# Final residual add and output store in the FFN block: separate completion semaphore for the last token tile

A Trainium2 kernel in raw Bass, reviewed for correctness before it was run.

## The reference

~~~python
import numpy as np
import jax
import jax.numpy as jnp
def _softmax(x, axis=-1):
    return jax.nn.softmax(x, axis=axis)
def _gelu(x):
    return jax.nn.gelu(x, approximate=True)
def _silu(x):
    return jax.nn.silu(x)
def _sigmoid(x):
    return jax.nn.sigmoid(x)
def _layernorm(x, axis=-1, eps=1e-05):
    m = jnp.mean(x, axis=axis, keepdims=True)
    v = jnp.var(x, axis=axis, keepdims=True)
    return (x - m) / jnp.sqrt(v + eps)
def _scatter_add(tgt, idx, src, axis=0):
    return tgt.at[idx].add(src)
def _segment_sum(src, seg, n):
    return jax.ops.segment_sum(src, seg, n)
kernel_name = 'mk_recurrent_d1_jaxref_r8_c43bff'
def setup_inputs(seed: int=0):
    np.random.seed(seed)
    _w = jnp.asarray
    def _L0_attn_setup():
        import jax, jax.numpy as jnp
        import numpy as np
        HIDDEN = 512
        HEAD_DIM = 128
        N_Q_HEADS = 32
        N_KV_HEADS = 8
        SLIDING_WINDOW = 128
        ROPE_THETA = 10000.0
        BATCH, SEQ = (1, 256)
        def _rope(t, pos):
            d = t.shape[-1]
            half = d // 2
            inv_freq = ROPE_THETA ** (-jnp.arange(half, dtype=jnp.float32) / half)
            ang = pos[:, None].astype(jnp.float32) * inv_freq[None, :]
            cos = jnp.cos(ang)[None, :, None, :]
            sin = jnp.sin(ang)[None, :, None, :]
            t1, t2 = (t[..., :half], t[..., half:])
            return jnp.concatenate([t1 * cos - t2 * sin, t1 * sin + t2 * cos], axis=-1)
        key = jax.random.key(seed)
        ks = jax.random.split(key, 5)
        w_scale = HIDDEN ** (-0.5)
        return {'x': jax.random.normal(ks[0], (BATCH, SEQ, HIDDEN), jnp.float32), 'wq': jax.random.normal(ks[1], (HIDDEN, N_Q_HEADS * HEAD_DIM), jnp.float32) * w_scale, 'wk': jax.random.normal(ks[2], (HIDDEN, N_KV_HEADS * HEAD_DIM), jnp.float32) * w_scale, 'wv': jax.random.normal(ks[3], (HIDDEN, N_KV_HEADS * HEAD_DIM), jnp.float32) * w_scale, 'wo': jax.random.normal(ks[4], (N_Q_HEADS * HEAD_DIM, HIDDEN), jnp.float32) * w_scale}
    _L0_attn_in = _L0_attn_setup()
    def _L0_ffn_setup():
        import jax, jax.numpy as jnp
        import numpy as np
        GROUP_SIZE = 128
        def dequantize(imatrix, scales, zeros, group_size, out_dtype):
            rs = jnp.repeat(scales, group_size, axis=0)
            rz = jnp.repeat(zeros, group_size, axis=0)
            return ((imatrix.astype(rs.dtype) - rz.astype(rs.dtype)) * rs).astype(out_dtype)
        key = jax.random.key(seed)
        ks = jax.random.split(key, 10)
        H, I, G = (512, 1792, GROUP_SIZE)
        B, S = (4, 256)
        x = jax.random.normal(ks[0], (B, S, H), dtype=jnp.float32)
        gate_w = jax.random.randint(ks[1], (H, I), 0, 16, dtype=jnp.int32)
        gate_z = jax.random.randint(ks[2], (H // G, I), 0, 16, dtype=jnp.int32)
        gate_s = jax.random.uniform(ks[3], (H // G, I), dtype=jnp.float32) * 0.01
        up_w = jax.random.randint(ks[4], (H, I), 0, 16, dtype=jnp.int32)
        up_z = jax.random.randint(ks[5], (H // G, I), 0, 16, dtype=jnp.int32)
        up_s = jax.random.uniform(ks[6], (H // G, I), dtype=jnp.float32) * 0.01
        down_w = jax.random.randint(ks[7], (I, H), 0, 16, dtype=jnp.int32)
        down_z = jax.random.randint(ks[8], (I // G, H), 0, 16, dtype=jnp.int32)
        down_s = jax.random.uniform(ks[9], (I // G, H), dtype=jnp.float32) * 0.01
        return {'x': x, 'gate_w': gate_w, 'gate_z': gate_z, 'gate_s': gate_s, 'up_w': up_w, 'up_z': up_z, 'up_s': up_s, 'down_w': down_w, 'down_z': down_z, 'down_s': down_s}
    _L0_ffn_in = _L0_ffn_setup()
    _d = {'L0_attn_x': _L0_attn_in['x'], 'L0_attn_wq': _L0_attn_in['wq'], 'L0_attn_wk': _L0_attn_in['wk'], 'L0_attn_wv': _L0_attn_in['wv'], 'L0_attn_wo': _L0_attn_in['wo'], 'L0_ffn_gate_w': _L0_ffn_in['gate_w'], 'L0_ffn_gate_z': _L0_ffn_in['gate_z'], 'L0_ffn_gate_s': _L0_ffn_in['gate_s'], 'L0_ffn_up_w': _L0_ffn_in['up_w'], 'L0_ffn_up_z': _L0_ffn_in['up_z'], 'L0_ffn_up_s': _L0_ffn_in['up_s'], 'L0_ffn_down_w': _L0_ffn_in['down_w'], 'L0_ffn_down_z': _L0_ffn_in['down_z'], 'L0_ffn_down_s': _L0_ffn_in['down_s']}
    _x0 = _d['L0_attn_x']
    _d['L0_attn_x'] = jax.random.normal(jax.random.fold_in(jax.random.key(seed), 1), (2, 512, 512), dtype=_x0.dtype)
    del _x0
    return _d
def reference(L0_attn_x, L0_attn_wq, L0_attn_wk, L0_attn_wv, L0_attn_wo, L0_ffn_gate_w, L0_ffn_gate_z, L0_ffn_gate_s, L0_ffn_up_w, L0_ffn_up_z, L0_ffn_up_s, L0_ffn_down_w, L0_ffn_down_z, L0_ffn_down_s):
    def _L0_attn_ref(x, wq, wk, wv, wo):
        import jax, jax.numpy as jnp
        import numpy as np
        HIDDEN = 512
        HEAD_DIM = 128
        N_Q_HEADS = 32
        N_KV_HEADS = 8
        SLIDING_WINDOW = 128
        ROPE_THETA = 10000.0
        BATCH, SEQ = (1, 256)
        def _rope(t, pos):
            d = t.shape[-1]
            half = d // 2
            inv_freq = ROPE_THETA ** (-jnp.arange(half, dtype=jnp.float32) / half)
            ang = pos[:, None].astype(jnp.float32) * inv_freq[None, :]
            cos = jnp.cos(ang)[None, :, None, :]
            sin = jnp.sin(ang)[None, :, None, :]
            t1, t2 = (t[..., :half], t[..., half:])
            return jnp.concatenate([t1 * cos - t2 * sin, t1 * sin + t2 * cos], axis=-1)
        B, S, _ = x.shape
        G = N_Q_HEADS // N_KV_HEADS
        sm_scale = HEAD_DIM ** (-0.5)
        q = (x @ wq).reshape(B, S, N_Q_HEADS, HEAD_DIM)
        k = (x @ wk).reshape(B, S, N_KV_HEADS, HEAD_DIM)
        v = (x @ wv).reshape(B, S, N_KV_HEADS, HEAD_DIM)
        pos = jnp.arange(S)
        q = _rope(q, pos)
        k = _rope(k, pos)
        qg = q.reshape(B, S, N_KV_HEADS, G, HEAD_DIM)
        scores = jnp.einsum('bqhgd,bshd->bhgqs', qg, k) * sm_scale
        i = pos[:, None]
        j = pos[None, :]
        allowed = (j <= i) & (j > i - SLIDING_WINDOW)
        neg = jnp.finfo(scores.dtype).min
        scores = jnp.where(allowed[None, None, None], scores, neg)
        attn = jax.nn.softmax(scores, axis=-1)
        out = jnp.einsum('bhgqs,bshd->bqhgd', attn, v).reshape(B, S, N_Q_HEADS * HEAD_DIM)
        return out @ wo
    def _L0_ffn_ref(x, gate_w, gate_z, gate_s, up_w, up_z, up_s, down_w, down_z, down_s):
        import jax, jax.numpy as jnp
        import numpy as np
        GROUP_SIZE = 128
        def dequantize(imatrix, scales, zeros, group_size, out_dtype):
            rs = jnp.repeat(scales, group_size, axis=0)
            rz = jnp.repeat(zeros, group_size, axis=0)
            return ((imatrix.astype(rs.dtype) - rz.astype(rs.dtype)) * rs).astype(out_dtype)
        dt = x.dtype
        gate_proj = dequantize(gate_w, gate_s, gate_z, GROUP_SIZE, dt)
        up_proj = dequantize(up_w, up_s, up_z, GROUP_SIZE, dt)
        down_proj = dequantize(down_w, down_s, down_z, GROUP_SIZE, dt)
        gate = jax.nn.silu(jnp.dot(x, gate_proj))
        up = jnp.dot(x, up_proj)
        return jnp.dot(gate * up, down_proj)
    x = L0_attn_x
    xn = _layernorm(x, axis=-1)
    s = _L0_attn_ref(xn, L0_attn_wq, L0_attn_wk, L0_attn_wv, L0_attn_wo)
    g = _silu(_L0_ffn_ref(xn, L0_ffn_gate_w, L0_ffn_gate_z, L0_ffn_gate_s, L0_ffn_up_w, L0_ffn_up_z, L0_ffn_up_s, L0_ffn_down_w, L0_ffn_down_z, L0_ffn_down_s))
    x = x + s * g
    return x
_drawn_inputs = setup_inputs
def setup_inputs(seed=0):
    import zlib
    import numpy as np
    out = dict(_drawn_inputs(seed))
    spreads = {}
    factors = {}
    for name, (base, spread) in spreads.items():
        noise = np.random.default_rng([zlib.crc32(name.encode()), seed]).standard_normal(out[name].shape)
        drawn = base * np.exp(spread * noise) if base else spread * noise
        out[name] = jnp.asarray(drawn.astype(out[name].dtype))
    for name, factor in factors.items():
        out[name] = (out[name] * factor).astype(out[name].dtype)
    return out
~~~

## The kernel before

This version passed the check below.

Parts that the change does not touch are left out, as marked.

~~~python
from contextlib import ExitStack
import numpy as np
import concourse.bass as bass
from concourse import mybir
F32 = mybir.dt.float32
F32R = mybir.dt.float32r
I32 = mybir.dt.int32
ALU = mybir.AluOpType
ACT = mybir.ActivationFunctionType
P = 128
BATCH, SEQ, HID = 2, 512, 512
TOK = BATCH * SEQ
KT = HID // P
TT = TOK // P
QB = SEQ // P
NKV, GQ = 8, 4
INTER = 1792
NI = INTER // P
PAIRS = NI // 2
EPS = 1e-5
MASKED = -3.0e38
def wait(eng, sem, count):
    if isinstance(count, int) and count <= 0:
        return
    eng.wait_ge(sem, count)
def three_passes(pe, out, stat, mov, first, last):
    pe.matmul(out, stat[1], mov[0], start=first, stop=False)
    pe.matmul(out, stat[0], mov[1], start=False, stop=False)
    return pe.matmul(out, stat[0], mov[0], start=False, stop=last)
class Shared:
    WORK = 11
    ROPE_AT = 9
    RING, DQ = 3, 2
    def __init__(self, nc, ctx):
        sb = lambda name, shape, dt=F32: ctx.enter_context(nc.sbuf_tensor(name, shape, dt))
        sem = lambda name: ctx.enter_context(nc.semaphore(name))
        self.ident = sb("ident_sb", [P, P])
        self.xt_hi = sb("xt_hi", [P, KT, TOK], F32R)
        self.xt_lo = sb("xt_lo", [P, KT, TOK], F32R)
        self.y = sb("y", [P, TT, HID])
        self.work = sb("work", [P, self.WORK, 512])
        self.w_hi = sb("w_hi", [P, 6, KT, P], F32R)
        self.w_lo = sb("w_lo", [P, 6, KT, P], F32R)
        self.ps = ctx.enter_context(nc.psum_tensor("ps", [P, 8, 512], F32))
        self.raw_in = [sem(f"ffn_raw_in{s}") for s in range(self.RING)]
        self.zero_off = sem("zero_off")
        self.scaled = sem("scaled")
        self.w_hi_done = sem("ffn_w_hi_done")
        self.w_split = sem("ffn_w_split")
        self.gu_ready = sem("gu_ready")
    def raw(self, s):
        w, z, sc = (self.work[:, 3 * s + i, :] for i in range(3))
        return w.bitcast(I32), z.bitcast(I32), sc
    def dq(self, q):
        return self.work[:, 3 * self.RING + q, :]
    def gate_up(self, pe, e, kind):
        ii, hf = ORDER[e]
        s, cols = FfnWeights.slot_of(kind, ii), slice(hf * 512, (hf + 1) * 512)
        for k in range(KT):
            last = three_passes(pe, self.ps[:, 2 * (e % 2) + kind, :], (self.w_hi[:, s, k, :], self.w_lo[:, s, k, :]),
                                (self.xt_hi[:, k, cols], self.xt_lo[:, k, cols]), k == 0, k == KT - 1)
        last.then_inc(self.gu_ready, 1)
GATE, UP, DOWN = 0, 1, 2
ORDER = [(0, 0), (0, 1), (1, 0), (1, 1)]
FIRST = [(GATE, 0), (UP, 0)]
IN_BODY = [(GATE, 1, 0), (UP, 1, 0), (DOWN, 0, 0), (GATE, 0, 1), (UP, 0, 1), (DOWN, 1, 0)]
IN_LAST = [(GATE, 1, 0), (UP, 1, 0), (DOWN, 0, 0), (DOWN, 1, 0)]
BESIDE = [(0,), (1,), (2, 3), (4, 5)]
BESIDE_LAST = [(0,), (1,), (2,), (3,)]
EARLY = 2
ZEROED = 4
class FfnWeights:
    def __init__(self, sh, weights):
        self.sh, self.weights = sh, weights
    @staticmethod
    def slot_of(kind, ii):
        return 4 + ii if kind == DOWN else 2 * ii + kind
    @staticmethod
    def index(n, at):
        return n * 6 + (2 + at)
    @staticmethod
    def piece(at):
        return FIRST[at + 2] if at < 0 else IN_BODY[at][:2]
    @staticmethod
    def ring_slot(at):
        return (2 + at) % Shared.RING
    def load(self, eng, n, at, kind, ii, pair):
        sh, s = self.sh, self.ring_slot(at)
        gate_w, gate_z, gate_s, up_w, up_z, up_s, down_w, down_z, down_s = self.weights
        to_w, to_z, to_s = sh.raw(s)
        wait(eng, sh.w_split, self.index(n, at) - sh.RING + 1)
        cols = bass.ds(pair * (2 * P) + ii * P, P)
        if kind == DOWN:
            row = bass.ds(pair * 2 + ii, 1)
            spread = lambda t: t[row, :].rearrange("a c -> (a c)").partition_broadcast(P)
            eng.dma_start(to_w, down_w[cols, :]).then_inc(sh.raw_in[s], 16)
            eng.dma_start(to_z, spread(down_z)).then_inc(sh.raw_in[s], 16)
            eng.dma_start(to_s, spread(down_s)).then_inc(sh.raw_in[s], 16)
        else:
            w, z, sc = (gate_w, gate_z, gate_s) if kind == GATE else (up_w, up_z, up_s)
            cut = lambda t: t.rearrange("p (k c) -> p k c", k=KT)
            eng.dma_start(cut(to_w), w[:, cols].rearrange("(k p) c -> p k c", p=P)).then_inc(sh.raw_in[s], 16)
            eng.dma_start(cut(to_z), z[:, cols].partition_broadcast(P)).then_inc(sh.raw_in[s], 16)
            eng.dma_start(cut(to_s), sc[:, cols].partition_broadcast(P)).then_inc(sh.raw_in[s], 16)
    def dequantise(self, dve, n, at):
        sh, s, q = self.sh, self.ring_slot(at), at % Shared.DQ
        k = self.index(n, at)
        w, z, sc = sh.raw(s)
        dve.wait_ge(sh.raw_in[s], (n * 2 + ((2 + at) // sh.RING + 1)) * 48)
        wait(dve, sh.w_split, k - sh.DQ + 1)
        dve.tensor_tensor(sh.dq(q), w, z, ALU.subtract).then_inc(sh.zero_off, 1)
        dve.wait_ge(sh.zero_off, k + 1)
        dve.tensor_tensor(sh.dq(q), sh.dq(q), sc, ALU.mult).then_inc(sh.scaled, 1)
    def target(self, kind, ii):
        flat = lambda w: w[:, self.slot_of(kind, ii), :, :].rearrange("p k c -> p (k c)")
        return flat(self.sh.w_hi), flat(self.sh.w_lo)
    def hi(self, act, n, at, kind, ii):
        act.wait_ge(self.sh.scaled, self.index(n, at) + 1)
        act.activation(self.target(kind, ii)[0], self.sh.dq(at % Shared.DQ), ACT.Copy).then_inc(self.sh.w_hi_done, 1)
    def lo(self, pool, n, at, kind, ii):
        hi, lo = self.target(kind, ii)
        pool.wait_ge(self.sh.w_hi_done, self.index(n, at) + 1)
        pool.tensor_tensor(lo, self.sh.dq(at % Shared.DQ), hi.bitcast(F32), ALU.subtract).then_inc(self.sh.w_split, 1)
def ffn_block(nc, sh, fw, x, out):
    gu_ready = sh.gu_ready
    with ExitStack() as ctx:
        sb = lambda name, shape, dt=F32: ctx.enter_context(nc.sbuf_tensor(name, shape, dt))
        sem = lambda name: ctx.enter_context(nc.semaphore(name))
        sil = sb("sil", [P, 2, 512])
        mid = sb("mid", [P, 2, 512])
        mid_hi = sb("mid_hi", [P, 2, TOK], F32R)
        mid_lo = sb("mid_lo", [P, 2, TOK], F32R)
        acc = sb("ffn_acc", [P, TT, HID])
        res = sb("res", [P, TT, HID])
        ps = sh.ps
        ps_down = ps[:, 4:8, :]
        gate_of = lambda t: ps[:, t % 4, :]
        silu_done = sem("silu_done")
        mid_done = sem("mid_done")
        mid_hi_done = sem("mid_hi_done")
        mid_split = sem("mid_split")
        down_ready = sem("down_ready")
        acc_done = sem("acc_done")
        res_in = sem("res_in")
        gate_done = sem("gate_done")
        gated = sem("gated")
        joined = sem("joined")
        stored = sem("stored")
        block = ctx.enter_context(nc.Block())
        def pieces(n, last, e):
            if last:
                return [(at, *IN_LAST[at]) for at in BESIDE_LAST[e]]
            return [(at, *IN_BODY[at]) for at in BESIDE[e] if not (first(n) and at < EARLY)]
        def first(n):
            return isinstance(n, int) and n == 0
        def over_pairs(eng, body):
            body(0, False)
            with eng.Fori(1, PAIRS - 1) as n:
                body(n, False)
            body(PAIRS - 1, True)
        @block.sync
        def _(sp):
            def body(n, last):
                for e in range(4):
                    for at, kind, ii, ahead in pieces(n, last, e):
                        fw.load(sp, n, at, kind, ii, n + ahead if ahead else n)
            over_pairs(sp, body)
            sp.dma_start(res[:, :, :], x.rearrange("(t p) h -> p t h", p=P)).then_inc(res_in, 16)
            for t in range(TT):
                sp.wait_ge(joined, t + 1)
                sp.dma_start(out[t * P:(t + 1) * P, :], res[:, t, :]).then_inc(stored, 16)
            sp.wait_ge(stored, 16 * TT)
        @block.tensor
        def _(pe):
            def gate_up(n, e):
                ii = ORDER[e][0]
                for kind in (GATE, UP):
                    wait(pe, sh.w_split, (fw.index(n, kind) if ii else fw.index(n, kind - 3)) + 1)
                    if kind == GATE:
                        wait(pe, silu_done, n * 4 + (e - 1))
                    else:
                        wait(pe, mid_done, n * 4 + (e - 1))
                    sh.gate_up(pe, e, kind)
            def down(after, t, last=False):
                pe.wait_ge(mid_split, after * 4 + (-1 if t < TT // 2 else 0))
                pe.wait_ge(sh.w_split, fw.index(after, -3 if last else -1) + 1)
                pe.wait_ge(acc_done, after * TT + (ZEROED - TT + t - 4 + 1))
                for ii in range(2):
                    done = three_passes(pe, ps_down[:, t % 4, :],
                                        (mid_hi[:, ii, t * P:(t + 1) * P], mid_lo[:, ii, t * P:(t + 1) * P]),
                                        fw.target(DOWN, ii), ii == 0, ii == 1)
                done.then_inc(down_ready, 1)
            def body(n, last):
                for e in range(2 if first(n) else 0, 4):
                    gate_up(n, e)
                    if e < 2:
                        for t in range(4 * e, 4 * e + 4):
                            down(n, t)
            over_pairs(pe, body)
            for t in range(TT):
                down(PAIRS, t, True)
        @block.scalar
        def _(act):
            def silu(n, e):
                act.wait_ge(gu_ready, n * 8 + (2 * e + 1))
                wait(act, mid_done, n * 4 + (e - 1))
                act.activation(sil[:, e % 2, :], ps[:, 2 * (e % 2) + GATE, :], ACT.Silu).then_inc(silu_done, 1)
            def hi_of_mid(n, e):
                ii, hf = ORDER[e]
                act.wait_ge(mid_done, n * 4 + (e + 1))
                if e < 2 and not first(n):
                    act.wait_ge(down_ready, n * TT - (TT - 4 * (e + 1)))
                act.activation(mid_hi[:, ii, hf * 512:(hf + 1) * 512], mid[:, e % 2, :], ACT.Copy).then_inc(mid_hi_done, 1)
            def body(n, last):
                for e in range(4):
                    split = pieces(n, last, e)
                    for at, kind, ii, _ahead in split[:1]:
                        fw.hi(act, n, at, kind, ii)
                    silu(n, e)
                    for at, kind, ii, _ahead in split[1:]:
                        fw.hi(act, n, at, kind, ii)
                    hi_of_mid(n, e)
            over_pairs(act, body)
            for t in range(TT):
                act.wait_ge(acc_done, ZEROED + TT * (PAIRS - 1) + t + 1)
                wait(act, gated, t - 3)
                act.activation(gate_of(t), acc[:, t, :], ACT.Silu).then_inc(gate_done, 1)
        @block.gpsimd
        def _(pool):
            def split_mid(n, e):
                ii, hf = ORDER[e]
                pool.wait_ge(mid_hi_done, n * 4 + (e + 1))
                cols = slice(hf * 512, (hf + 1) * 512)
                pool.tensor_tensor(mid_lo[:, ii, cols], mid[:, e % 2, :], mid_hi[:, ii, cols].bitcast(F32),
                                   ALU.subtract).then_inc(mid_split, 1)
            def body(n, last):
                for e in range(4):
                    for at, kind, ii, _ahead in pieces(n, last, e):
                        fw.lo(pool, n, at, kind, ii)
                    split_mid(n, e)
            for t in range(0, TT, TT // ZEROED):
                pool.memset(acc[:, t:t + TT // ZEROED, :], 0.0).then_inc(acc_done, 1)
            over_pairs(pool, body)
            for t in range(TT - 1):
                if t == 0:
                    pool.wait_ge(res_in, 16)
                pool.wait_ge(gated, t + 1)
                pool.tensor_tensor(res[:, t, :], acc[:, t, :], res[:, t, :], ALU.add).then_inc(joined, 1)
        @block.vector
        def _(dve):
            def middle(n, e):
                dve.wait_ge(gu_ready, n * 8 + (2 * e + 2))
                dve.wait_ge(silu_done, n * 4 + (e + 1))
                wait(dve, mid_split, n * 4 + (e - 1))
                dve.tensor_tensor(mid[:, e % 2, :], sil[:, e % 2, :], ps[:, 2 * (e % 2) + UP, :], ALU.mult).then_inc(mid_done, 1)
            def accumulate(after, t):
                dve.wait_ge(down_ready, after * TT + (t + 1 - TT))
                dve.tensor_tensor(acc[:, t, :], ps_down[:, t % 4, :], acc[:, t, :], ALU.add).then_inc(acc_done, 1)
            def gate(t):
                dve.wait_ge(gate_done, t + 1)
                dve.tensor_tensor(acc[:, t, :], gate_of(t), sh.y[:, t, :], ALU.mult).then_inc(gated, 1)
            def body(n, last):
                for e in range(4):
                    for at, _kind, _ii, _ahead in pieces(n, last, e):
                        fw.dequantise(dve, n, at)
                    middle(n, e)
                    if e < 2 and not first(n):
                        for t in range(4 * e, 4 * e + 4):
                            accumulate(n, t)
            dve.wait_ge(acc_done, ZEROED)
            over_pairs(dve, body)
            for t in range(TT):
                accumulate(PAIRS, t)
                if t >= 1:
                    gate(t - 1)
            gate(TT - 1)
            dve.wait_ge(gated, TT)
            dve.wait_ge(joined, TT - 1)
            dve.tensor_tensor(res[:, TT - 1, :], acc[:, TT - 1, :], res[:, TT - 1, :], ALU.add).then_inc(joined, 1)
def attention_block(nc, sh, fw, x, wq, wk, wv, wo, cos_in, sin_in, causal_in, keep_in, ident_in):
    K_, Q_, V_, WO_ = 0, 1, 5, 6
    NPIECE = 10
    RING = 5
    UNITS = NKV * BATCH
    ident, xt_hi, xt_lo, y, w_hi, w_lo = sh.ident, sh.xt_hi, sh.xt_lo, sh.y, sh.w_hi, sh.w_lo
    raw = [sh.work[:, s, :] for s in range(RING)]
    roped = sh.work[:, Shared.ROPE_AT:Shared.ROPE_AT + 2, :]
    xin = y
    PROJ = 7
    TURN = 6
    with ExitStack() as ctx:
        sb = lambda name, shape, dt=F32: ctx.enter_context(nc.sbuf_tensor(name, shape, dt))
        sem = lambda name: ctx.enter_context(nc.semaphore(name))
        q_hi = sb("q_hi", [P, 2, GQ, SEQ], F32R)
        q_lo = sb("q_lo", [P, 2, GQ, SEQ], F32R)
        v_t = sb("v_t", [P, SEQ])
        v_hi = sb("v_hi", [P, 2, QB, P], F32R)
        v_lo = sb("v_lo", [P, 2, QB, P], F32R)
        probs = sb("probs", [P, GQ, P])
        o_hi = sb("o_hi", [P, 2, GQ, P], F32R)
        o_lo = sb("o_lo", [P, 2, GQ, P], F32R)
        k_hi = sb("k_hi", [P, 2, SEQ], F32R)
        k_lo = sb("k_lo", [P, 2, SEQ], F32R)
        pt_hi = sb("pt_hi", [P, 2, GQ * P], F32R)
        pt_lo = sb("pt_lo", [P, 2, GQ * P], F32R)
        wo_hi = sb("wo_hi", [P, 2 * GQ * HID], F32R)
        wo_lo = sb("wo_lo", [P, 2 * GQ * HID], F32R)
        cos = sb("cos", [P, SEQ])
        sin = sb("sin", [P, SEQ])
        kept = sb("kept", [P, 2, GQ * P])
        causal = sb("causal_sb", [P, P])
        keep = sb("keep_sb", [P, 2, P])
        neg_max = sb("neg_max", [P, GQ])
        total = sb("total", [P, GQ])
        waited = sb("waited", [P, 1])
        preload = sb("preload", [P, 2])
        inv = sb("inv", [P, GQ])
        stats = sb("stats", [P, TT, 6])
        mv = sb("mv", [P, TT, 2])
        var, root, r0, r2, corr, rstd = (sb(name, [P, TT]) for name in ("var", "root", "r0", "r2", "corr", "rstd"))
        ps = sh.ps
        ps_proj = ps[:, 0:3, :]
        ps_pt = ps[:, 3, :]
        ps_score = ps[:, 4:6, :].rearrange("p a (h w c) -> p (a h) w c", h=2, w=2)
        ps_o = ps[:, 6, :]
        ps_y = ps[:, 7, :]
        x_in = [sem(f"x_in{t}") for t in range(TT)]
        ident_ld = sem("ident_ld")
        stat_done = sem("stat_done")
        var_done = sem("var_done")
        root_done = sem("root_done")
        newton = sem("newton")
        xn_done = sem("xn_done")
        turned = sem("turned")
        xt_hi_done = sem("xt_hi_done")
        xt_done = sem("xt_done")
        y_zeroed = sem("y_zeroed")
        table_in = sem("table_in")
        raw_in = [sem(f"att_raw_in{s}") for s in range(RING)]
        w_hi_done = sem("w_hi_done")
        w_split = sem("w_split")
        proj_ready = sem("proj_ready")
        proj_drained = sem("proj_drained")
        v_hi_done = sem("v_hi_done")
        sin_done = sem("sin_done")
        cos_done = sem("cos_done")
        rope_hi = sem("rope_hi")
        rope_split = sem("rope_split")
        scores_ready = sem("scores_ready")
        folded = sem("folded")
        max_done = sem("max_done")
        exp_done = sem("exp_done")
        inv_done = sem("inv_done")
        probs_ready = sem("probs_ready")
        pt_ready = sem("pt_ready")
        kept_done = sem("kept_done")
        pt_hi_done = sem("pt_hi_done")
        pt_split = sem("pt_split")
        o_ready = sem("o_ready")
        o_hi_done = sem("o_hi_done")
        o_split = sem("o_split")
        y_ready = sem("y_ready")
        y_added = sem("y_added")
        block = ctx.enter_context(nc.Block())
        def over_heads(eng, body):
            body(0, False)
            with eng.Fori(1, NKV - 1) as g:
                body(g, False)
            body(NKV - 1, True)
        def windows(j):
            return range(0 if j else 1, 2)
        def parts(unit, j):
            return unit * (2 * QB - 1) + (2 * j - 1 if j else 0)
        def load_weight(eng, g, p):
            s = p % RING
            wait(eng, w_split, g * NPIECE + (p - RING + 1))
            if p >= WO_:
                src = wo[bass.ds(g * (GQ * P) + (p - WO_) * P, P), :]
                dst = raw[s][:, :]
            else:
                w, col = (wk, g * P) if p == K_ else (wv, g * P) if p == V_ else (wq, g * (GQ * P) + (p - Q_) * P)
                src = w[:, bass.ds(col, P)].rearrange("(k p) c -> p k c", p=P)
                dst = raw[s][:, :].rearrange("p (k c) -> p k c", k=KT)
            eng.dma_start(dst, src).then_inc(raw_in[s], 16)
        def split_target(g, p):
            if p < WO_:
                flat = lambda w: w[:, p, :, :].rearrange("p k c -> p (k c)")
                return flat(w_hi), flat(w_lo)
            half = (g & 1) * (GQ * HID)
            at = bass.ds(half + (p - WO_) * HID, HID)
            return wo_hi[:, at], wo_lo[:, at]
        def weight_hi(act, g, p):
            act.wait_ge(raw_in[p % RING], g * 32 + (p // RING + 1) * 16)
            act.activation(split_target(g, p)[0], raw[p % RING][:, :], ACT.Copy).then_inc(w_hi_done, 1)
        def weight_lo(pool, g, p):
            pool.wait_ge(w_hi_done, g * NPIECE + (p + 1))
            hi, lo = split_target(g, p)
            pool.tensor_tensor(lo, raw[p % RING][:, :], hi.bitcast(F32), ALU.subtract).then_inc(w_split, 1)
        SPLIT_AT = {(0, 0): (0,), (0, 1): (1,), (0, 2): (2,), (0, 3): (3, 4), (1, 0): (5,), (1, 1): (6,),
                    (1, 2): (7, 8), (1, 3): (9,)}
        FFN_AT = {(0, 3): (-2,), (1, 0): (-1,), (1, 1): (0,), (1, 2): (1,)}
        BEFORE, AFTER = (1, 3, 5), (2, 4, None)
        BANK = ((0, 1, 2, 0, 1, 2, 0), (1, 2, 0, 1, 2, 0, 1))
        FREE = ((-1, 0, -2), (-2, -1, 0))
        bank = lambda b, k: ps_proj[:, BANK[b][k], :]
        GROUP = TT // 2
        @block.sync
        def _(sp):
            def load_x(tiles):
                for t in tiles:
                    sp.dma_start(xin[:, t, :], x[t * P:(t + 1) * P, :]).then_inc(x_in[t], 16)
            load_x(range(0, GROUP, 2))
            for p in range(2):
                load_weight(sp, 0, p)
            load_x(range(GROUP, TT, 2))
            sp.dma_start(cos[:, :], cos_in).then_inc(table_in, 16)
            sp.dma_start(sin[:, :], sin_in).then_inc(table_in, 16)
            sp.dma_start(causal[:, :], causal_in).then_inc(table_in, 16)
            sp.dma_start(keep[:, :, :], keep_in).then_inc(table_in, 16)
            for p in range(2, NPIECE):
                load_weight(sp, 0, p)
            def body(g, last):
                if not last:
                    for p in range(NPIECE):
                        load_weight(sp, g + 1, p)
            over_heads(sp, body)
            sp.wait_ge(w_split, NKV * NPIECE)
            for at in range(-2, EARLY):
                fw.load(sp, 0, at, *fw.piece(at), 0)
        @block.tensor
        def _(pe):
            def project(g, unit, b, k):
                wait(pe, w_split, g * NPIECE + (k + 1))
                wait(pe, proj_drained, unit * PROJ + (k - 2 if k >= 3 else FREE[b][k]))
                for t in range(KT):
                    cols = slice(b * SEQ, (b + 1) * SEQ)
                    last = three_passes(pe, bank(b, k), (w_hi[:, k, t, :], w_lo[:, k, t, :]),
                                        (xt_hi[:, t, cols], xt_lo[:, t, cols]), t == 0, t == KT - 1)
                last.then_inc(proj_ready, 1)
            def turn_v(unit, b):
                pe.wait_ge(proj_drained, unit * PROJ + TURN)
                for t in range(QB):
                    last = pe.transpose(bank(b, TURN)[:, t * P:(t + 1) * P], v_t[:, t * P:(t + 1) * P], ident[:, :])
                last.then_inc(proj_ready, 1)
            def scores(n, unit, b, j, heads=range(GQ)):
                wait(pe, exp_done, n * GQ)
                w0 = windows(j)[0]
                for h in heads:
                    wait(pe, rope_split, unit * 5 + (h + 2))
                    q = [t[:, b, h, j * P:(j + 1) * P] for t in (q_hi, q_lo)]
                    k = [t[:, b, (j - 1 + w0) * P:(j + 1) * P] for t in (k_hi, k_lo)]
                    last = three_passes(pe, ps_score[:, h, w0:2, :].rearrange("p w c -> p (w c)"), q, k, True, True)
                    if h == GQ - 1:
                        last.then_inc(scores_ready, 1)
            def turn_probs(n):
                for h in range(GQ):
                    pe.wait_ge(probs_ready, n * GQ + (h + 1))
                    last = pe.transpose(ps_pt[:, h * P:(h + 1) * P], probs[:, h, :], ident[:, :])
                last.then_inc(pt_ready, 1)
            def weigh_values(n, unit, b, j):
                pe.wait_ge(proj_drained, unit * PROJ + PROJ)
                wait(pe, o_split, n)
                for i, w in enumerate(windows(j)):
                    pe.wait_ge(pt_split, parts(unit, j) + (i + 1))
                    v = [t[:, b, j - 1 + w, :] for t in (v_hi, v_lo)]
                    last = three_passes(pe, ps_o[:, :], v, (pt_hi[:, w, :], pt_lo[:, w, :]), i == 0, w == 1)
                last.then_inc(o_ready, 1)
            def project_out(g, b, j):
                if (b, j) == (0, 0):
                    if isinstance(g, int) and g == 0:
                        return
                    owner = g + 1
                else:
                    owner = g
                    wait(pe, w_split, g * NPIECE + NPIECE)
                n = g * 8 + (4 * b + j)
                pe.wait_ge(o_split, n)
                wait(pe, y_added, n - 1)
                par = (j - 1) % 2
# ... lines 480 to 508 left out
            def body(g, last):
                for b in range(2):
                    unit = g * 2 + b
                    ahead = not (last and b == 1)
                    gn, un, bn = (g, g * 2 + 1, 1) if b == 0 else (g + 1, g * 2 + 2, 0)
                    for j in range(QB):
                        n = g * 8 + (4 * b + j)
# ... lines 516 to 537 left out
        def _(act):
            def rope_target(b, i):
                return (k_hi[:, b, :], k_lo[:, b, :]) if i == 0 else (q_hi[:, b, i - 1, :], q_lo[:, b, i - 1, :])
            def hi_of_roped(unit, b, i):
                act.wait_ge(proj_drained, unit * PROJ + (i + 1))
# ... lines 543 to 599 left out
            def body(g, last):
                for b in range(2):
                    ahead = not (last and b == 1)
                    unit = g * 2 + b
                    un, bn = (g * 2 + 1, 1) if b == 0 else (g * 2 + 2, 0)
                    for j in range(QB):
                        n = g * 8 + (4 * b + j)
# ... lines 607 to 624 left out
                        if not last:
                            for p in SPLIT_AT[b, j]:
                                if p < WO_:
                                    act.wait_ge(proj_ready, (g * 2 + 1) * PROJ + (p + 1))
                                else:
                                    wait(act, y_ready, g * 8)
                                weight_hi(act, g + 1, p)
# ... lines 632 to 634 left out
        def _(pool):
            def lo_of_roped(unit, b, i):
                pool.wait_ge(rope_hi, unit * 5 + (i + 1))
                hi, lo = (k_hi[:, b, :], k_lo[:, b, :]) if i == 0 else (q_hi[:, b, i - 1, :], q_lo[:, b, i - 1, :])
                pool.tensor_tensor(lo, roped[:, (5 * b + i) % 2, :], hi.bitcast(F32), ALU.subtract).then_inc(rope_split, 1)
            def lo_of_probs(unit, j):
# ... lines 641 to 653 left out
            def body(g, last):
                for b in range(2):
                    ahead = not (last and b == 1)
                    unit = g * 2 + b
                    un, bn = (g * 2 + 1, 1) if b == 0 else (g * 2 + 2, 0)
                    for j in range(QB):
                        lo_of_probs(unit, j)
# ... lines 661 to 674 left out
        def _(dve):
# ... lines 676 to 682 left out
            def variance(group):
                c = slice(group * GROUP, (group + 1) * GROUP)
                dve.wait_ge(var_done, GROUP * (group + 1) + group)
                dve.tensor_scalar(var[:, c], mv[:, c, 1], EPS, None, ALU.add).then_inc(var_done, 1)
            def normed(group):
                c = slice(group * GROUP, (group + 1) * GROUP)
# ... lines 689 to 695 left out
                dve.wait_ge(newton, done + 3)
                dve.tensor_scalar(r2[:, c], corr[:, c], -0.5, 1.5, ALU.mult, ALU.add).then_inc(newton, 1)
                dve.wait_ge(newton, done + 4)
                dve.tensor_tensor(rstd[:, c], r0[:, c], r2[:, c], ALU.mult).then_inc(newton, 1)
# ... lines 700 to 715 left out
            def rope(unit, b, i):
# ... lines 717 to 723 left out
                dve.wait_ge(cos_done, unit * 5 + (i + 1))
                dve.tensor_tensor(roped[:, par, :], at, roped[:, par, :], ALU.add).then_inc(proj_drained, 1)
            def fold_and_max(n, j):
                dve.wait_ge(scores_ready, n + 1)
# ... lines 728 to 730 left out
                if j:
                    dve.copy_predicated(own, over_h(causal[:, :]).bitcast(I32), ps_score[:, :, 0, :]).then_inc(folded, 1)
                else:
                    dve.tensor_tensor(own, own, over_h(causal[:, :]), ALU.add).then_inc(folded, 1)
                dve.wait_ge(folded, n + 1)
                dve.tensor_reduce(neg_max[:, :], own, mybir.AxisListType.X, ALU.max, negate=True).then_inc(max_done, 1)
# ... lines 737 to 749 left out
            def add_y(g, b, j):
# ... lines 751 to 756 left out
                if isinstance(g, int) and g == 0 and tile < TT - 1:
                    dve.tensor_copy(y[:, tile, :], ps_y).then_inc(y_added, 1)
                else:
                    dve.tensor_tensor(y[:, tile, :], ps_y, y[:, tile, :], ALU.add).then_inc(y_added, 1)
            statistics(range(0, GROUP))
            variance(0)
# ... lines 763 to 779 left out
            def body(g, last):
                for b in range(2):
                    ahead = not (last and b == 1)
                    unit = g * 2 + b
                    un, bn = (g * 2 + 1, 1) if b == 0 else (g * 2 + 2, 0)
                    for j in range(QB):
                        n = g * 8 + (4 * b + j)
# ... lines 787 to 833 left out
def kernel(**inputs):
# ... lines 835 to 839 left out
    aps = {name: nc.dram_tensor(name, a.shape, mybir.dt.from_np(a.dtype), kind="ExternalInput").ap()
           for name, a in arrays.items()}
    out = nc.dram_tensor("out", (BATCH, SEQ, HID), F32, kind="ExternalOutput").ap()
# ... lines 843 to 846 left out
~~~

## The change

The tail of the FFN block adds the gated product to the residual `x`, tile by tile. Pool does tiles 0 to 6 and the Vector engine does tile 7. Previously the Vector add shared the semaphore `joined` with Pool, so it had to wait for all seven Pool adds before it could make the eighth increment. The change gives tile 7 its own semaphore, `last_joined`, so the Vector add can run as soon as its gated product is ready and overlap Pool's adds. The sync engine then waits on `last_joined` before it stores that tile.

~~~diff
--- before.py
+++ after.py
@@ -143,8 +143,9 @@
         acc_done = sem("acc_done")
         res_in = sem("res_in")
         gate_done = sem("gate_done")
         gated = sem("gated")
+        last_joined = sem("last_joined")
         joined = sem("joined")
         stored = sem("stored")
         block = ctx.enter_context(nc.Block())
         def pieces(n, last, e):
@@ -166,9 +167,12 @@
                         fw.load(sp, n, at, kind, ii, n + ahead if ahead else n)
             over_pairs(sp, body)
             sp.dma_start(res[:, :, :], x.rearrange("(t p) h -> p t h", p=P)).then_inc(res_in, 16)
             for t in range(TT):
-                sp.wait_ge(joined, t + 1)
+                if t < TT - 1:
+                    sp.wait_ge(joined, t + 1)
+                else:
+                    sp.wait_ge(last_joined, 1)
                 sp.dma_start(out[t * P:(t + 1) * P, :], res[:, t, :]).then_inc(stored, 16)
             sp.wait_ge(stored, 16 * TT)
         @block.tensor
         def _(pe):
@@ -274,10 +278,9 @@
                 if t >= 1:
                     gate(t - 1)
             gate(TT - 1)
             dve.wait_ge(gated, TT)
-            dve.wait_ge(joined, TT - 1)
-            dve.tensor_tensor(res[:, TT - 1, :], acc[:, TT - 1, :], res[:, TT - 1, :], ALU.add).then_inc(joined, 1)
+            dve.tensor_tensor(res[:, TT - 1, :], acc[:, TT - 1, :], res[:, TT - 1, :], ALU.add).then_inc(last_joined, 1)
 def attention_block(nc, sh, fw, x, wq, wk, wv, wo, cos_in, sin_in, causal_in, keep_in, ident_in):
     K_, Q_, V_, WO_ = 0, 1, 5, 6
     NPIECE = 10
     RING = 5
~~~

## The check

The check is the build for the chip, then a run in the instruction-level simulator with its race detector on. The run must end, and the outputs must be finite and agree with the reference within bounds. The ways it can end:

A. it passes
B. a data race: two accesses to the same memory (SBUF, PSUM or DRAM) that nothing orders, a PSUM bank conflict among them
C. a semaphore race: a wait that different increments can meet, or an increment or clear that is not ordered with a wait and can change what the wait sees
D. deadlock or hang: instructions wait on each other for ever, whether the build finds the cycle, the simulator stops, or the run times out
E. NaN or inf turns up in an output or on the way
F. wrong values: finite, but they differ from the reference by more than the check allows
G. a read of memory that was never written or still holds another tile's data, or an access out of bounds
H. the build refuses the kernel: no space, an operand or instruction that the hardware rules do not allow, or a check of the builder such as low-precision accumulation
I. the chip stops the program with an error

## The review, before the run

**Residual buffer `res`, the riskiest place.** One DMA on the sync queue writes all eight tiles: `sp.dma_start(res[:, :, :], ...).then_inc(res_in, 16)`. Pool reads tiles 0..6 and the Vector engine reads tile 7.

Pool is ordered after the load by `pool.wait_ge(res_in, 16)` at t == 0. The Vector engine has no wait on `res_in` anywhere. Before the change it got the order at second hand. `dve.wait_ge(joined, TT - 1)` needs seven Pool increments, and each of those follows Pool's wait on `res_in`. That line is now gone.

Other paths from the load's completion to the Vector add:
- `dve.wait_ge(gated, TT)` is met by the Vector engine's own gates. It orders acc[:, 7, :], not `res`.
- `gate(t)` waits on `gate_done` from Scalar. Scalar waits on `acc_done` and `gated`, neither of which follows `res_in`.
- `accumulate` waits on `down_ready` from Tensor, which waits on `mid_split`, `w_split` and `acc_done`. Pool makes its `mid_split` and `w_split` increments before it reaches the `res_in` wait.
- The `raw_in` waits concern DMAs issued before the residual load. The Trainium skill's "DMA: Bandwidth & Descriptors" page says only the full completion count shows that a DMA's data has landed, so issue order gives nothing.
- `joined` and `stored` are now waited on by sync only.

No path remains. The DMA's write of res[:, 7, :] is unordered with the Vector read of it, and with the Vector write back to the same bytes.

**Would values show it?** Probably not. The last weight load is index(6, 3) = 41 and waits for `w_split` >= 39, which is reached around e = 0 of the last pair. The 2 MiB residual load goes out then. The Vector engine still has three or so middles, most of the 8 accumulates in the last body, 8 in the tail and 8 gates. By the fixed-cost-plus-bandwidth fit the load takes only several microseconds, so the bytes should be there in time. A NaN or stale read is therefore unlikely. A detector that follows semaphore order rather than simulated time still has an unordered pair.

**Semaphore counts.** `joined` now gets 7 increments, all from Pool, against sync waits of 1..7. `last_joined` gets 1 increment from the Vector engine against one wait for 1. `gated` gets 8, with waits up to 8. `stored` gets 8 × 16, and the final wait is 128. Each of `joined` and `last_joined` has a single producer, so the split introduces no semaphore ambiguity.

**Deadlock.** The Vector add waits for less than before, and sync's waits are all reachable. Safe.

**Stores.** Tiles 0..6 leave after Pool's add. Tile 7 leaves after `last_joined`, and sync has already passed `joined` 7. The output DMA is ordered after the Vector write. Safe.

**Vector and Pool overlap.** Pool touches res and acc tiles 0..6 and the Vector engine touches tile 7, so the bytes are disjoint. The shared SBUF port can only delay one of them.

**Same-engine order on acc[:, 7, :].** `gate(TT - 1)` increments `gated`, and `dve.wait_ge(gated, TT)` follows it. Safe.

**PSUM.** The change touches no bank. Reuse of `gate_of(t)` is still held by `wait(act, gated, t - 3)`.

**Shapes, dtypes, space.** The operands are unchanged fp32 [128, 512] tiles. One semaphore is added. No new SBUF is used.

**Numerics.** The same arithmetic on the same operands.

The place that deserves the least trust is the Vector add of res[:, TT - 1, :] after the loss of the `joined` wait. A `dve.wait_ge(res_in, 16)` before it would restore the order without serialising on Pool.

Chances: A 6%, B 89%, C 2%, D 1%, E 0.5%, F 0.5%, G 1%, H 0%, I 0%.

Forecast: B.

## The result

The version failed with a data race.

~~~text
RaceCondition: Single-core race (core 0)
READ(res) without proper synchronization with prior op WRITE(res) that updates res_in to 16, but this READ only waited on res_in >= 0. The prior op is SDMA packets on HWDGE queue of SP (qSPDynamicHW) engines 0,1,2,3,4,5,6,7,8,9,10,11,12,13,14,15 (#214 on engine 0).
Prior Instruction I-4297 :  SP DMACopy out=[dt.float32@res_set:[[4096, 128], [512, 8], [1, 512]]] in=[dt.float32@L0_attn_x_set:[[512, 128], [65536, 8], [1, 512]]] queue=qSPDynamicHW mode=Copy oob_is_err=True cce_op=AluOpType.bypass single_packet=False ant_dge_precooked=True  update:S[res_in]+=16
Current Instruction I-5374 : DVE TensorTensor wait:S[gated]>=8 out=[dt.float32@res_set+3584:[[4096, 128], [1, 512]]] in=[dt.float32@ffn_acc_set+3584:[[4096, 128], [1, 512]], dt.float32@res_set+3584:[[4096, 128], [1, 512]]] op=AluOpType.add  update:S[last_joined]++1
~~~

## The repair

A later version passed the same check. Against the failing version:

~~~diff
--- before.py
+++ after.py
@@ -272,18 +272,19 @@
                         for t in range(4 * e, 4 * e + 4):
                             accumulate(n, t)
             dve.wait_ge(acc_done, ZEROED)
             over_pairs(dve, body)
             for t in range(TT):
                 accumulate(PAIRS, t)
                 if t >= 1:
                     gate(t - 1)
             gate(TT - 1)
+            dve.wait_ge(res_in, 16)
             dve.wait_ge(gated, TT)
             dve.tensor_tensor(res[:, TT - 1, :], acc[:, TT - 1, :], res[:, TT - 1, :], ALU.add).then_inc(last_joined, 1)
 def attention_block(nc, sh, fw, x, wq, wk, wv, wo, cos_in, sin_in, causal_in, keep_in, ident_in):
     K_, Q_, V_, WO_ = 0, 1, 5, 6
     NPIECE = 10
     RING = 5
     UNITS = NKV * BATCH
     ident, xt_hi, xt_lo, y, w_hi, w_lo = sh.ident, sh.xt_hi, sh.xt_lo, sh.y, sh.w_hi, sh.w_lo
     raw = [sh.work[:, s, :] for s in range(RING)]
~~~

## Why

**The fault.** The residual tile buffer is filled by one DMA on the sync queue:

`sp.dma_start(res[:, :, :], x.rearrange("(t p) h -> p t h", p=P)).then_inc(res_in, 16)`

It covers all eight tiles. Two compute engines then add into the buffer. Pool takes tiles 0 to 6, behind `pool.wait_ge(res_in, 16)`. The Vector engine takes tile 7 and has no wait on `res_in` of its own.

In the version before the change, which passed, the Vector engine was ordered indirectly. `dve.wait_ge(joined, TT - 1)` asks for seven increments. All seven come from Pool's adds, since the eighth was the Vector engine's own and came later. Each Pool add follows Pool's wait on `res_in`. So `joined` at 7 implied `res_in` at 16.

The change gave the last add its own semaphore and deleted that wait. It looked like a wait needed only because two producers shared `joined`, but it was also the only path from the load's completion to the Vector read.

What remains in front of the add is `dve.wait_ge(gated, TT)`. The Vector engine makes all eight `gated` increments itself, in `gate(t)`. That orders `acc[:, 7, :]` and says nothing about `res`. Following it back through `gate_done`, `acc_done`, `down_ready`, `mid_split` and `w_split` never reaches `res_in`: Pool makes its last `mid_split` and `w_split` increments in `over_pairs(pool, body)`, before its wait on `res_in`.

**The message.** The prior instruction writes `res_set` with `[[4096, 128], [512, 8], [1, 512]]`, which is all eight tiles. The current one reads `res_set+3584`, and 3584 = 7 × 512, so it is tile 7. It carries only `wait:S[gated]>=8`. The detector found that the read "only waited on res_in >= 0" where 16 is needed, and reported the pair.

**The repair.** The single added line is `dve.wait_ge(res_in, 16)`, placed in Vector program order before the add. It restores the missing edge directly and does not make the Vector engine wait for Pool's adds. `res_in` is incremented once, by 16, and is never decreased in the block, so two engines can wait on the same value. This is a cure and not a silenced check: the read, and the write back to the same bytes, now start after the load's full completion count. The version with this line passed.

**Not part of the fault.** The new `last_joined` semaphore, its increment and sync's branch on `t < TT - 1` stay unchanged in the version that passed. Their counts are sound: seven increments of `joined` for waits 1 to 7, and one of `last_joined` for a wait of 1.

**Not settled.** No output values of the failing version are shown, so it is not known whether tile 7 came out right there. Nothing shown says how late or early the load landed relative to the add. No timing of either version is shown.

## On a chip

The chip could be harmed: the code leaves nothing to hold the Vector add until the load has landed, and the Trainium skill's "DMA: Bandwidth & Descriptors" page makes the full completion count the only sign that a DMA's data is there. With a late load, the add would use old bytes in `res[:, 7, :]`, or the load would overwrite the sum with plain `x`. The code lets sync issue the load well before the add, so it may usually arrive in time; no chip run is shown.

## The review in hindsight

The review was right, and the deciding step was to ask what the deleted wait had carried besides its own count: "`dve.wait_ge(joined, TT - 1)` needs seven Pool increments, and each of those follows Pool's wait on `res_in`." It then followed other chains into the Vector engine, through `gated`, `gate_done`, `down_ready` and `raw_in`, and found none that starts from `res_in`. In particular, it saw that Pool's `mid_split` and `w_split` increments come before Pool's wait on `res_in`.

It also kept two questions apart. Its estimate that the 2 MiB load would probably land in time led it away from NaN and wrong values, but it did not take that estimate as an order. The tool's report matches the place it named, and the line it proposed, `dve.wait_ge(res_in, 16)`, is the line the repair added.

There is no real flaw in the argument. The timing estimate is not confirmed or refuted by the run.

## What to carry to other kernels

When a change removes or narrows a semaphore wait, list everything the wait implied through its producers, not only the event it is named after. Here a wait on another engine's adds also carried the completion of a DMA into a shared buffer. For each engine that reads or writes a DMA-filled buffer, look for its own wait on that DMA's full count or a chain of waits that starts from one: either, ahead of the access, orders it after the load. A load issued long before its use is not ordered by that distance.
